# Vector-engine ordering in a four-layer GNN kernel: the first layer's final projection callbacks and the self-wait step counters of the later stages

A Trainium2 kernel in raw Bass, reviewed for correctness before it was run.

## The reference

~~~python
import numpy as np
import jax
import jax.numpy as jnp
def _softmax(x, axis=-1):
    return jax.nn.softmax(x, axis=axis)
def _gelu(x):
    return jax.nn.gelu(x, approximate=True)
def _silu(x):
    return jax.nn.silu(x)
def _sigmoid(x):
    return jax.nn.sigmoid(x)
def _layernorm(x, axis=-1, eps=1e-05):
    m = jnp.mean(x, axis=axis, keepdims=True)
    v = jnp.var(x, axis=axis, keepdims=True)
    return (x - m) / jnp.sqrt(v + eps)
def _scatter_add(tgt, idx, src, axis=0):
    return tgt.at[idx].add(src)
def _segment_sum(src, seg, n):
    return jax.ops.segment_sum(src, seg, n)
kernel_name = 'mk_gnn_preln_d4_gnn_r8_87a4b0'
def setup_inputs(seed: int=0):
    np.random.seed(seed)
    _w = jnp.asarray
    def _rec_inputs():
        import jax
        import jax.numpy as jnp
        _gk = jax.random.key(seed)
        x = -0.000202 + 1 * jax.random.normal(jax.random.fold_in(_gk, 1), (12500, 64), jnp.float32)
        _s = jax.random.randint(jax.random.fold_in(_gk, 2), (100000,), 0, 12500, jnp.int32)
        _d = jax.random.randint(jax.random.fold_in(_gk, 3), (100000,), 0, 12500, jnp.int32)
        _loop = jnp.arange(12500, dtype=jnp.int32)
        src = jnp.concatenate([_s, _d, _loop])
        dst = jnp.concatenate([_d, _s, _loop])
        _o = jnp.argsort(dst, stable=True)
        src = src[_o]
        dst = dst[_o]
        edge_attr_32 = -5.16925e-05 + 1.00005 * jax.random.normal(jax.random.fold_in(_gk, 12), (212500, 32), jnp.float32)
        edge_weight = jax.random.uniform(jax.random.fold_in(_gk, 14), (212500,), jnp.float32, 0.0, 0.999999)
        node_vec1 = 0.0014194 + 1.00024 * jax.random.normal(jax.random.fold_in(_gk, 15), (12500, 1), jnp.float32)
        return (x, src, dst, edge_attr_32, edge_weight, node_vec1)
    x, src, dst, edge_attr_32, edge_weight, node_vec1 = _rec_inputs()
    def _L0_gnn_setup():
        import jax, jax.numpy as jnp
        import numpy as np
        N_NODES = 12500
        N_EDGES = 200000
        IN_CH = 64
        OUT_CH = 64
        key = jax.random.key(seed)
        ks = jax.random.split(key, 8)
        x = jax.random.normal(ks[0], (N_NODES, IN_CH), dtype=jnp.float32)
        edge_index = jax.random.randint(ks[1], (2, N_EDGES), 0, N_NODES, dtype=jnp.int64)
        edge_weight = jax.random.uniform(ks[2], (N_EDGES,), dtype=jnp.float32)
        s1 = 1.0 / np.sqrt(IN_CH)
        s2 = 1.0 / np.sqrt(2 * IN_CH)
        pool_w = jax.random.uniform(ks[3], (IN_CH, IN_CH), minval=-s1, maxval=s1, dtype=jnp.float32)
        pool_b = jax.random.uniform(ks[4], (IN_CH,), minval=-s1, maxval=s1, dtype=jnp.float32)
        final_w = jax.random.uniform(ks[5], (OUT_CH, 2 * IN_CH), minval=-s2, maxval=s2, dtype=jnp.float32)
        final_b = jax.random.uniform(ks[6], (OUT_CH,), minval=-s2, maxval=s2, dtype=jnp.float32)
        coef = jnp.float32(0.5)
        return {'x': x, 'edge_index': edge_index, 'edge_weight': edge_weight, 'pool_w': pool_w, 'pool_b': pool_b, 'final_w': final_w, 'final_b': final_b, 'coef': coef}
    _L0_gnn_all = _L0_gnn_setup()
    _L0_gnn_in = {k: v for k, v in _L0_gnn_all.items() if k in ('pool_w', 'pool_b', 'final_w', 'final_b', 'coef')}
    del _L0_gnn_all
    def _L1_gnn_setup():
        import jax, jax.numpy as jnp
        import numpy as np
        N = 12500
        E = 200000
        D = 64
        L = 4
        EPS = 1e-05
        key = jax.random.key(seed)
        k = jax.random.split(key, 4)
        x = jax.random.normal(k[0], (N, D), dtype=jnp.float32)
        edge_index = jax.random.randint(k[1], (2, E), 0, N, dtype=jnp.int32)
        Ws = jax.random.normal(k[2], (L, D, D), dtype=jnp.float32) * (1.0 / np.sqrt(D))
        bs = jnp.zeros((L, D), dtype=jnp.float32)
        ln_w = jnp.ones((L, D), dtype=jnp.float32)
        ln_b = jnp.zeros((L, D), dtype=jnp.float32)
        return {'x': x, 'edge_index': edge_index, 'Ws': Ws, 'bs': bs, 'ln_w': ln_w, 'ln_b': ln_b}
    _L1_gnn_all = _L1_gnn_setup()
    _L1_gnn_in = {k: v for k, v in _L1_gnn_all.items() if k in ('Ws', 'bs', 'ln_w', 'ln_b')}
    del _L1_gnn_all
    def _L2_gnn_setup():
        import jax, jax.numpy as jnp
        import numpy as np
        N = 6250
        E = 200000
        IN_DIM = 64
        OUT_DIM = 64
        key = jax.random.key(seed)
        ks = jax.random.split(key, 8)
        mu = jax.random.normal(ks[0], (N, IN_DIM), dtype=jnp.float32)
        x = jax.random.normal(ks[1], (N, 1), dtype=jnp.float32)
        edge_index = jax.random.randint(ks[2], (2, E), 0, N, dtype=jnp.int64)
        edge_w = jax.random.uniform(ks[3], (E,), dtype=jnp.float32)
        W1 = jax.random.normal(ks[4], (OUT_DIM, 1), dtype=jnp.float32) * (1.0 / 1.0)
        W2 = jax.random.normal(ks[5], (OUT_DIM, 1), dtype=jnp.float32) * (1.0 / 1.0)
        W3 = jax.random.normal(ks[6], (OUT_DIM, IN_DIM), dtype=jnp.float32) * (1.0 / np.sqrt(IN_DIM))
        W4 = jax.random.normal(ks[7], (OUT_DIM, 3 * OUT_DIM), dtype=jnp.float32) * (1.0 / np.sqrt(3 * OUT_DIM))
        return {'mu': mu, 'x': x, 'edge_index': edge_index, 'edge_w': edge_w, 'W1': W1, 'W2': W2, 'W3': W3, 'W4': W4}
    _L2_gnn_all = _L2_gnn_setup()
    _L2_gnn_in = {k: v for k, v in _L2_gnn_all.items() if k in ('W1', 'W2', 'W3', 'W4')}
    del _L2_gnn_all
    def _L3_gnn_setup():
        import jax, jax.numpy as jnp
        import numpy as np
        N_NODES = 12500
        N_EDGES = 400000
        EDGE_OUT = 32
        HID = 128
        NODE_OUT = 64
        N_GRAPHS = 16
        key = jax.random.key(seed)
        ks = jax.random.split(key, 9)
        x = jax.random.normal(ks[0], (N_NODES, 64), dtype=jnp.float32)
        edge_index = jax.random.randint(ks[1], (2, N_EDGES), 0, N_NODES, dtype=jnp.int64)
        edge_attr = jax.random.normal(ks[2], (N_EDGES, EDGE_OUT), dtype=jnp.float32)
        u = jax.random.normal(ks[3], (N_GRAPHS, 1), dtype=jnp.float32)
        batch = jnp.sort(jax.random.randint(ks[4], (N_NODES,), 0, N_GRAPHS, dtype=jnp.int64))
        d_in = 3 * EDGE_OUT + 1
        W1 = jax.random.normal(ks[5], (d_in, HID), dtype=jnp.float32) / np.sqrt(d_in)
        b1 = jnp.zeros((HID,), dtype=jnp.float32)
        W2 = jax.random.normal(ks[6], (HID, NODE_OUT), dtype=jnp.float32) / np.sqrt(HID)
        b2 = jnp.zeros((NODE_OUT,), dtype=jnp.float32)
        return {'x': x, 'edge_index': edge_index, 'edge_attr': edge_attr, 'u': u, 'batch': batch, 'W1': W1, 'b1': b1, 'W2': W2, 'b2': b2}
    _L3_gnn_all = _L3_gnn_setup()
    _L3_gnn_in = {k: v for k, v in _L3_gnn_all.items() if k in ('u', 'W1', 'b1', 'W2', 'b2')}
    del _L3_gnn_all
    return {'x': x, 'src': src, 'dst': dst, 'edge_attr_32': edge_attr_32, 'edge_weight': edge_weight, 'node_vec1': node_vec1, 'L0_gnn_pool_w': _L0_gnn_in['pool_w'], 'L0_gnn_pool_b': _L0_gnn_in['pool_b'], 'L0_gnn_final_w': _L0_gnn_in['final_w'], 'L0_gnn_final_b': _L0_gnn_in['final_b'], 'L0_gnn_coef': _L0_gnn_in['coef'], 'L1_gnn_Ws': _L1_gnn_in['Ws'], 'L1_gnn_bs': _L1_gnn_in['bs'], 'L1_gnn_ln_w': _L1_gnn_in['ln_w'], 'L1_gnn_ln_b': _L1_gnn_in['ln_b'], 'L2_gnn_W1': _L2_gnn_in['W1'], 'L2_gnn_W2': _L2_gnn_in['W2'], 'L2_gnn_W3': _L2_gnn_in['W3'], 'L2_gnn_W4': _L2_gnn_in['W4'], 'L3_gnn_u': _L3_gnn_in['u'], 'L3_gnn_W1': _L3_gnn_in['W1'], 'L3_gnn_b1': _L3_gnn_in['b1'], 'L3_gnn_W2': _L3_gnn_in['W2'], 'L3_gnn_b2': _L3_gnn_in['b2']}
def reference(x, src, dst, edge_attr_32, edge_weight, node_vec1, L0_gnn_pool_w, L0_gnn_pool_b, L0_gnn_final_w, L0_gnn_final_b, L0_gnn_coef, L1_gnn_Ws, L1_gnn_bs, L1_gnn_ln_w, L1_gnn_ln_b, L2_gnn_W1, L2_gnn_W2, L2_gnn_W3, L2_gnn_W4, L3_gnn_u, L3_gnn_W1, L3_gnn_b1, L3_gnn_W2, L3_gnn_b2):
    import jax
    import jax.numpy as jnp
    def _L0_gnn_ref(x, edge_index, edge_weight, pool_w, pool_b, final_w, final_b, coef):
        import jax, jax.numpy as jnp
        import numpy as np
        N_NODES = 12500
        N_EDGES = 200000
        IN_CH = 64
        OUT_CH = 64
        src, dst = (edge_index[0], edge_index[1])
        all_src = jnp.concatenate([src, dst], axis=0)
        all_dst = jnp.concatenate([dst, src], axis=0)
        mask = all_src != all_dst
        neighbors = jnp.concatenate([x[src], x[dst]], axis=0)
        ew = jnp.concatenate([edge_weight, edge_weight], axis=0)
        edge_features = neighbors * (1.0 + coef * ew[:, None])
        pooled = jax.nn.relu(edge_features @ pool_w.T + pool_b)
        pooled = jnp.where(mask[:, None], pooled, -jnp.inf)
        agg = jax.ops.segment_max(pooled, all_dst, num_segments=x.shape[0])
        agg = jnp.maximum(agg, 0.0)
        h = jnp.concatenate([x, agg], axis=-1)
        return jax.nn.relu(h @ final_w.T + final_b)
    def _L1_gnn_ref(x, edge_index, Ws, bs, ln_w, ln_b):
        import jax, jax.numpy as jnp
        import numpy as np
        N = 12500
        E = 200000
        D = 64
        L = 4
        EPS = 1e-05
        src, dst = (edge_index[0], edge_index[1])
        n = x.shape[0]
        deg = jnp.zeros((n,), x.dtype).at[dst].add(1.0) + 1.0
        dinv = jax.lax.rsqrt(deg)
        enorm = (dinv[src] * dinv[dst])[:, None]
        self_norm = (dinv * dinv)[:, None]
        h = x
        for l in range(Ws.shape[0]):
            hw = h @ Ws[l]
            agg = jnp.zeros_like(hw).at[dst].add(enorm * hw[src])
            agg = agg + self_norm * hw + bs[l]
            mean = jnp.mean(agg)
            var = jnp.mean(jnp.square(agg - mean))
            hn = ln_w[l] * (agg - mean) * jax.lax.rsqrt(var + EPS) + ln_b[l]
            h = jax.nn.relu(hn)
        return h
    def _L2_gnn_ref(mu, x, edge_index, edge_w, W1, W2, W3, W4):
        import jax, jax.numpy as jnp
        import numpy as np
        N = 6250
        E = 200000
        IN_DIM = 64
        OUT_DIM = 64
        relu = jax.nn.relu
        n_nodes = mu.shape[0]
        h_x = relu(x @ W1.T)
        h_e = relu(edge_w[:, None] @ W2.T)
        h_mu = relu(mu @ W3.T)
        dst = edge_index[1]
        src = edge_index[0]
        cat_feat = jnp.concatenate([h_x[dst], h_e, h_mu[dst]], axis=1)
        agg = jax.ops.segment_sum(cat_feat, src, num_segments=n_nodes)
        agg = relu(agg @ W4.T)
        return relu(h_x + h_mu + agg)
    def _L3_gnn_ref(x, edge_index, edge_attr, u, batch, W1, b1, W2, b2):
        import jax, jax.numpy as jnp
        import numpy as np
        N_NODES = 12500
        N_EDGES = 400000
        EDGE_OUT = 32
        HID = 128
        NODE_OUT = 64
        N_GRAPHS = 16
        N = x.shape[0]
        row = edge_index[0]
        seg_sum = jax.ops.segment_sum(edge_attr, row, num_segments=N)
        seg_max = jax.ops.segment_max(edge_attr, row, num_segments=N)
        cnt = jax.ops.segment_sum(jnp.ones((edge_attr.shape[0], 1), edge_attr.dtype), row, num_segments=N)
        seg_mean = seg_sum / jnp.maximum(cnt, 1.0)
        seg_max = jnp.where(cnt > 0, seg_max, 0.0)
        h = jnp.concatenate([seg_sum, seg_max, seg_mean, u[batch]], axis=1)
        h = jax.nn.relu(h @ W1 + b1)
        return h @ W2 + b2
    edge_index = jnp.stack([src, dst])
    batch0 = jnp.zeros((12500,), jnp.int32)
    h = jnp.maximum(_layernorm(x, axis=-1), 0.0)
    x = x + _L0_gnn_ref(h, edge_index, edge_weight, L0_gnn_pool_w, L0_gnn_pool_b, L0_gnn_final_w, L0_gnn_final_b, L0_gnn_coef)
    h = jnp.maximum(_layernorm(x, axis=-1), 0.0)
    x = x + _L1_gnn_ref(h, edge_index, L1_gnn_Ws, L1_gnn_bs, L1_gnn_ln_w, L1_gnn_ln_b)
    h = jnp.maximum(_layernorm(x, axis=-1), 0.0)
    x = x + _L2_gnn_ref(h, node_vec1, edge_index, edge_weight, L2_gnn_W1, L2_gnn_W2, L2_gnn_W3, L2_gnn_W4)
    h = jnp.maximum(_layernorm(x, axis=-1), 0.0)
    x = x + _L3_gnn_ref(h, edge_index, edge_attr_32, L3_gnn_u, batch0, L3_gnn_W1, L3_gnn_b1, L3_gnn_W2, L3_gnn_b2)
    return x
_drawn_inputs = setup_inputs
def setup_inputs(seed=0):
    import zlib
    import numpy as np
    out = dict(_drawn_inputs(seed))
    spreads = {'L1_gnn_bs': (0.0, 0.1),
     'L1_gnn_ln_w': (1.0, 0.2),
     'L1_gnn_ln_b': (0.0, 0.1),
     'L3_gnn_b1': (0.0, 0.746),
     'L3_gnn_b2': (0.0, 0.542)}
    factors = {'L0_gnn_pool_b': 5.498, 'L0_gnn_final_b': 2.762, 'L3_gnn_u': 7.386}
    for name, (base, spread) in spreads.items():
        noise = np.random.default_rng([zlib.crc32(name.encode()), seed]).standard_normal(out[name].shape)
        drawn = base * np.exp(spread * noise) if base else spread * noise
        out[name] = jnp.asarray(drawn.astype(out[name].dtype))
    for name, factor in factors.items():
        out[name] = (out[name] * factor).astype(out[name].dtype)
    return out
~~~

## The kernel before

This version passed the check below.

Parts that the change does not touch are left out, as marked.

~~~python
import concourse.bass as bass
from concourse import mybir
from contextlib import ExitStack
F32 = mybir.dt.float32
BF16 = mybir.dt.bfloat16
I32 = mybir.dt.int32
ALU = mybir.AluOpType
ACT = mybir.ActivationFunctionType
AX = mybir.AxisListType
D = 64
AD = 32
P = 128
GT = 7
KC = 4
CE = KC * P
RW = D + AD + 4
C_DST, C_WP, C_WN, C_SRC = 96, 97, 98, 99
D0 = RW - D
BIG = 3.4028234e38
SELF = 1e33
EPS = 1e-5
LAYERS = 4
def sizes(n_nodes, n_edges):
    nj = -(-n_nodes // (P * GT * 2)) * GT * 2
    tiles = -(-n_edges // (P * KC * 8)) * KC * 8
    return nj, tiles
def wait(eng, sem, value, turns=None):
    if isinstance(value, int):
        if value > 0:
            eng.wait_ge(sem, value)
        return
    eng.wait_ge(sem, value)
    if turns is not None:
        eng.sem_inc(turns, 1)
def gnn_kernel(nc, n_nodes, n_edges, a, out):
    NJ, TILES = sizes(n_nodes, n_edges)
    NP = NJ * P
    EP = TILES * P
    H = EP // 2
    NCH = TILES // (2 * KC)
    NIT = NCH // 4
    NG = NJ // GT
    GW = GT * D
    assert NP > n_nodes or EP == n_edges
    assert NJ <= P and NIT >= 2
    def dram(name, shape, dt):
        return nc.dram_tensor(name, shape, dt, kind="Internal").ap()
# ... lines 48 to 59 left out
    with ctx:
        def sb(name, shape, dt=F32):
            return ctx.enter_context(nc.sbuf_tensor(name, shape, dt))
        sems = {}
        def sem(name):
            if name not in sems:
                sems[name] = ctx.enter_context(nc.semaphore(name))
            return sems[name]
        X = sb("X", [P, NJ * D])
        Hn = sb("Hn", [P, NJ * D])
        T = sb("T", [P, NJ * D])
        AGB = sb("AG", [P, max(NJ * D, 3 * GT * P + 768, 3 * TILES + 8)])
        AG = AGB[:, 0:NJ * D]
        EA = sb("EA", [P, max(4 * TILES, NJ * D, 13 * CE + 8)])
        def v3(t, j0=0, n=NJ):
            return t[:, j0 * D:(j0 + n) * D].rearrange("p (j d) -> p j d", d=D)
        def group(t, g):
            return t[:, bass.ds(g * GW, GW)].rearrange("p (j d) -> p j d", d=D)
        s_q = EA[:, 0:TILES]
        pen_q = EA[:, TILES:2 * TILES]
        w_q = EA[:, 2 * TILES:3 * TILES]
        srcf_q = EA[:, 3 * TILES:4 * TILES]
        KEYS = AGB[:, 0:2 * (TILES + KC)].bitcast(BF16).rearrange("p (i t) -> p i t", i=4)
        dstf_q = AGB[:, 2 * (TILES + KC):2 * (TILES + KC) + TILES]
        SI = T[:, 0:TILES].bitcast(I32)
        DI = T[:, TILES:2 * TILES].bitcast(I32)
        tmp_i = dstf_q.bitcast(I32)
        G = sb("G", [P, 4, KC * P])
        M = sb("M", [P, 2, 2 * CE], BF16)
        L = sb("L", [P, 2, CE])
        S = sb("S", [P, 2, CE])
        R = sb("R", [P, 4, CE])
        RT = sb("RT", [P, 4, 8, RW])
        RTf = RT[:, :, :, :].rearrange("p s q r -> p (s q r)")
        Gs = RTf[:, 0:2 * CE].rearrange("p (s e) -> p s e", s=2)
        RD = RT[:, :, :, :].rearrange("p s q r -> p s (q r)")[:, :, 0:CE]
        IDX = sb("IDX", [P, 4, 8], I32)
        OH = sb("OH", [P, 2, 4, KC, P], BF16)
# ... lines 98 to 103 left out
        DX = Gf[:, 0:TILES + 1].bitcast(I32)
        MD = Rf[:, 0:TILES // 2].bitcast(BF16)
# ... lines 106 to 109 left out
        def ea(cols):
            o = off[0]
            off[0] += cols
            return EA[:, o:o + cols]
        KS = [ea(CE + 4) for _ in range(2)]
        MK = [ea(CE // 2).bitcast(BF16) for _ in range(2)]
        MP = [ea(CE) for _ in range(2)]
# ... lines 117 to 120 left out
        Z = sb("Z", [P, 2, GT * P])
        junk_look = Z[:, :, :].rearrange("p a b -> p (a b)")[:, 0:8 * P].rearrange("p (x k e) -> p x k e", x=2, k=KC)
        ZTs = Gf[:, 0:GT * P]
        DG = [AGB[:, i * GT * P:(i + 1) * GT * P] for i in range(2)]
        HS = AGB[:, 2 * GT * P:3 * GT * P]
# ... lines 126 to 128 left out
        CARG = L[:, 0, 0:GW]
        CR = sb("CR", [P, 2 * D])
        CR2 = sb("CR2", [P, D])
        def node(name, dt=F32):
            return sb(name, [P, NJ], dt)
        cnt = [node("cnt_dst"), node("cnt_src")]
        beg = [node("beg_dst"), node("beg_src")]
# ... lines 136 to 163 left out
        HC = sb("HC", [P, 4, P])
# ... lines 165 to 186 left out
        PS = ctx.enter_context(nc.psum_tensor("PS", [P, 8 * 512], F32))
        def bank(i, n=1):
            return PS[:, i * 512:(i + n) * 512]
        def bc(ap, shape):
            while len(ap.shape) < len(shape):
                ap = ap.unsqueeze(len(ap.shape))
            return ap.broadcast_to(shape)
        def rowbc(row, mid):
            return row.unsqueeze(1).broadcast_to([P, mid, row.shape[1]])
        def dbc(ap, n):
            return bass.AP(tensor=ap.tensor, offset=ap.offset, ap=[[0, n], [1, ap.shape[-1]]])
        runs64 = runs.rearrange("r (h d) -> (r h) d", d=D)
        runs_l064 = runs_l0.rearrange("r (h d) -> (r h) d", d=D)
# ... lines 200 to 202 left out
        W = {"params": 0}
        N1, N2, N3, N4, N8 = 0, NCH, 2 * NCH, 3 * NCH, 7 * NCH
        QA, QB, QC, QD, QE = 0, NG, 2 * NG, 6 * NG, 7 * NG
        ZF = 2 * GT * P
        FW = H * 2 * D // P
        NZ = -(-FW // ZF)
# ... lines 209 to 372 left out
        def _(pool):
            pool.iota(iota_i[:, :], [[1, P]], base=0, channel_multiplier=0).then_inc(sem("iota"), 1)
            pool.iota(pidx_i[:, :], [[0, 1]], base=0, channel_multiplier=1).then_inc(sem("iota"), 1)
            pool.iota(na[:, :].bitcast(I32), [[1, NJ]], base=0, channel_multiplier=NJ).then_inc(sem("iota"), 1)
            def gather_pass(used, n0, name, done, tables):
                wait(pool, sem("table_out"), tables, sem("pool_turns"))
# ... lines 379 to 445 left out
        def _(pe):
            def fwd(i, src, n, arrived, value):
                wait(pe, arrived, value)
                wait(pe, sem("pt_free"), n - 1)
                for k in range(KC):
                    t = pe.transpose(bank(i % 2)[:, k * P:(k + 1) * P], src[:, k * P:(k + 1) * P], ident[:, :])
                return t.then_inc(sem("fwd"), 1)
            def back(i, n, r):
                wait(pe, sem("scanned"), n + 1)
# ... lines 455 to 458 left out
            def project(K, rhs, n0):
                def step(n, s):
# ... lines 461 to 465 left out
                    wait(pe, sem("zts_ready"), n + 1)
                    wait(pe, sem("zo_used"), n)
                    for k in range(GT):
                        t = pe.matmul(bank(2)[:, k * D:(k + 1) * D], ZTs[0:K, k * P:(k + 1) * P], rhs, start=True, stop=True)
# ... lines 470 to 533 left out
            HB = 2 * NCH
# ... lines 535 to 557 left out
            def key_col(i, q):
                return RT[:, i, q, C_SRC:C_SRC + 1].broadcast_to([P, P])
            def fwd2(it, i):
                wait(pe, sem(f"fill_in{i}"), it * 16 + 16)
# ... lines 562 to 645 left out
            with pe.Fori(1, NG // 2) as g:
                mlp(g * 2, 0)
                mlp(g * 2 + 1, 1)
            project(2 * D, finalw[:, :], QB)
            def total(col, n):
                wait(pe, sem("part_sum"), n)
# ... lines 652 to 662 left out
        def _(act):
# ... lines 664 to 692 left out
            wait(act, sem("w4_act"), 3)
            act.sem_inc(sem("w4_copied"), 1)
            root(1)
            project(D, QA)
# ... lines 697 to 769 left out
            def out3(it, i, c, first, uses):
# ... lines 771 to 784 left out
                wait(act, sem("r2_half"), c * 2 + 2)
                act.sem_inc(sem("r2_ready"), 1)
            for i in range(4):
                step3(0, i, True)
# ... lines 789 to 802 left out
            with act.Fori(1, NG) as g:
                mlp(g)
            project(2 * D, QB)
            root(3)
            with act.Fori(0, LAYERS) as l:
# ... lines 808 to 818 left out
        def _(dve):
            order = [0]
            def then(ins):
                order[0] += 1
                ins.then_inc(sem("dve_order"), 1)
                dve.wait_ge(sem("dve_order"), order[0])
            class Steps:
                def __init__(self, name, base):
                    self.sem, self.base, self.k = sem(name), base, 0
                def __call__(self, ins):
                    self.k += 1
                    ins.then_inc(self.sem, 1)
                    dve.wait_ge(self.sem, self.base + self.k)
            def f3(t):
                return t.rearrange("p (j d) -> p j d", d=D)
            wait(dve, sem("iota"), 3)
            then(dve.tensor_copy(iota_f[:, :], iota_i[:, :]))
# ... lines 836 to 844 left out
            then(dve.memset(HC[:, :, :], 0.0))
            dve.sem_inc(sem("consts"), 1)
            dve.sem_inc(sem("hist_zero"), 1)
            wait(dve, sem("params"), W["params"])
            for i in range(2):
                dve.tensor_scalar(w12r[:, 2 * i:2 * i + 1], w12c[:, i:i + 1], 0.0, None, ALU.max)
                then(dve.tensor_scalar(w12r[:, 2 * i + 1:2 * i + 2], w12c[:, i:i + 1], -1.0, 0.0, ALU.mult, ALU.max))
            dve.sem_inc(sem("w12_ready"), 1)
            dve.tensor_tensor(MD, DX[:, 1:TILES + 1], DX[:, 0:TILES], ALU.is_equal).then_inc(sem("md_ready"), 1)
            def norm(n):
# ... lines 855 to 861 left out
                then(dve.reciprocal(nd[:, :], na[:, :]))
                then(dve.scalar_tensor_tensor(v3(Hn), v3(Hn), 0.0, bc(nd[:, :], [P, NJ, D]), ALU.max, ALU.mult))
            norm(1)
            then(dve.memset(KEYS, 0.0))
# ... lines 866 to 874 left out
            then(dve.tensor_scalar(pen_q, pen_q, -SELF, None, ALU.mult))
            dve.tensor_scalar(vpos[:, :], vin[:, :], 0.0, None, ALU.max)
            then(dve.tensor_scalar(vneg[:, :], vin[:, :], -1.0, 0.0, ALU.mult, ALU.max))
            wait(dve, sem("same_dst"), 16)
            def project(n0, make, post):
# ... lines 880 to 883 left out
                def consume(g):
                    n = g + n0
                    wait(dve, sem("zo"), n + 1)
                    post(g).then_inc(sem("zo_used"), 1)
                produce(0, 0)
                produce(1, 1)
# ... lines 890 to 899 left out
                consume(NG - 1)
                wait(dve, sem("zo_used"), n0 + NG, sem("dve_turns"))
            def z3(s, K):
                return Z[:, s, 0:GT * K].rearrange("p (j d) -> p j d", d=K)
            zo = f3(bank(2)[:, 0:GW])
            project(QA, lambda g, s: dve.tensor_scalar(z3(s, D), group(Hn, g), 1.0, None, ALU.mult),
                    lambda g: dve.tensor_scalar(group(T, g), zo, 1.0, None, ALU.mult))
            dve.sem_inc(sem("t_ready"), 1)
            dve.memset(Z[:, :, :], 0.0).then_inc(sem("zeroed"), 1)
            def onehots(q, s, h, digits):
# ... lines 910 to 914 left out
            def scan(i, n, data, op0, op1, first=False, name="scanned"):
                mask = M[:, i // 2, (i % 2) * CE:(i % 2 + 1) * CE]
                init = 0.0 if first else S[:, 1 - i % 2, CE - 1:CE]
                return dve.tensor_tensor_scan(S[:, i % 2, :], mask, data, init, op0, op1)
            def masks_there(it, i, done):
                if i % 2 == 0:
# ... lines 921 to 931 left out
            def scan1(it, i, first):
# ... lines 933 to 936 left out
                wait(dve, sem("scanned"), n)
                scan(i, n, L[:, i % 2, :], ALU.mult, ALU.max, first).then_inc(sem("scanned"), 1)
            def step1(it, i, first):
                c = it * 4 + i
# ... lines 941 to 954 left out
            for i in range(2):
                then(dve.tensor_tensor_scan(HC[0:NJ, 2 + i, :], ones[0:NJ, :], HC[0:NJ, i, :], 0.0, ALU.mult, ALU.add))
                then(dve.tensor_copy(hoff[0:NJ, i:i + 1], HC[0:NJ, 2 + i, P - 1:P]))
            dve.sem_inc(sem("row_sums"), 1)
            wait(dve, sem("row_offs"), 1)
            then(dve.tensor_copy(hoff[0:NJ, :], bank(6)[0:NJ, 0:2]))
# ... lines 961 to 965 left out
            def row_of(dst, e, w):
                then(dve.tensor_scalar(w, e, float(H), float(-(2 * H - 1)), ALU.is_ge, ALU.mult))
                then(dve.scalar_tensor_tensor(w, e, 2.0, w, ALU.mult, ALU.add))
                return w
            for i in range(2):
                then(dve.tensor_scalar(has[i][:, :], cnt[i][:, :], 1.0, None, ALU.min))
                then(dve.tensor_tensor(na[:, :], beg[i][:, :], cnt[i][:, :], ALU.add))
                then(dve.tensor_scalar(nb[:, :], na[:, :], float(H), None, ALU.is_gt))
                then(dve.scalar_tensor_tensor(span[i][:, :], beg[i][:, :], float(H), nb[:, :], ALU.is_lt, ALU.mult))
                then(dve.tensor_scalar(na[:, :], na[:, :], -1.0, 0.0, ALU.add, ALU.max))
                row_of(None, na[:, :], nb[:, :])
                then(dve.tensor_copy(endrow[i][:, :], nb[:, :]))
# ... lines 978 to 980 left out
            then(dve.tensor_copy(begrow[:, :], nb[:, :]))
            dve.sem_inc(sem("rows_ready"), 1)
            then(dve.tensor_scalar(nb[:, :], cnt[1][:, :], 1.0, None, ALU.max))
            then(dve.reciprocal(rcnt[:, :], nb[:, :]))
            then(dve.tensor_scalar(pen2[:, :], span[1][:, :], BIG, -BIG, ALU.mult, ALU.add))
# ... lines 986 to 988 left out
            HB = 2 * NCH
# ... lines 990 to 999 left out
                for k in range(KC):
                    t = dve.scalar_tensor_tensor(junk_rank[:, x, k, :], bank(4)[:, k * P:(k + 1) * P],
                                                 RT[:, i, x * KC + k, C_SRC:C_SRC + 1], earlier[:, :],
                                                 ALU.is_equal, ALU.mult, accum_out=inr[:, x, k:k + 1])
                t.then_inc(sem("ranked"), 1)
            def look(h, i, x):
                wait(dve, sem("lookups"), h + 1)
                for k in range(KC):
                    t = dve.scalar_tensor_tensor(junk_look[:, x, k, :], bank(6 + x)[:, k * P:(k + 1) * P],
                                                 1.0, OH[:, x, 1, k, :],
                                                 ALU.mult, ALU.mult, accum_out=lku[:, x, k:k + 1])
                t.then_inc(sem("looked"), 1)
            def pos(it, i):
                c = it * 4 + i
                wait(dve, sem("looked"), c * 2 + 2)
                wait(dve, sem("ranked"), c * 2 + 2)
                if not isinstance(it, int):
                    wait(dve, sem(f"scattered{i}"), it * 128)
                dve.tensor_tensor(IDX[:, i, :], inr[:, :, :].rearrange("p x k -> p (x k)"),
                                  lku[:, :, :].rearrange("p x k -> p (x k)"), ALU.add).then_inc(sem("pos_ready"), 1)
            def scan2(it, i, first):
                n = it * 4 + i + N2
                wait(dve, sem("fwd"), n + 1)
                masks_there(it, i, NIT)
                wait(dve, sem("back2"), it * 4 + i - 1)
                wait(dve, sem("scanned"), n)
                scan(i, n, bank(0), ALU.mult, ALU.add, first).then_inc(sem("scanned"), 1)
                wait(dve, sem("scanned"), n + 1)
                dve.sem_inc(sem("pt_free"), 1)
            def message(it, i):
                c = it * 4 + i
                q = c * 8
                wait(dve, sem("back2"), c + 1)
                if not isinstance(it, int):
                    wait(dve, sem(f"scattered{i}"), it * 128)
                m = RT[:, i, :, 0:D]
                dve.tensor_tensor(m, bank(1).rearrange("p (q d) -> p q d", d=D),
                                  bc(s_q[:, bass.ds(q, 8)], [P, 8, D]), ALU.mult).then_inc(sem("msg_scaled"), 1)
                wait(dve, sem("msg_scaled"), c + 1)
                dve.tensor_tensor(m, m, bc(pen_q[:, bass.ds(q, 8)], [P, 8, D]), ALU.add).then_inc(sem("msg_ready"), 1)
            def step2(it, i):
                c = it * 4 + i
                h = c * 2
                onehots2(c * 8 + KC, 1, h + 1)
                wait(dve, sem("pay_ready"), c + 1)
                wait(dve, sem("pos_ready"), c)
                ranks(h, i, 0)
                scan2(it, i, isinstance(it, int) and i == 0)
                look(h, i, 0)
                onehots2(c * 8 + 2 * KC, 0, h + 2)
                ranks(h + 1, i, 1)
                message(it, i)
                look(h + 1, i, 1)
                pos(it, i)
            wait(dve, sem("fill_zero"), 16 * NZ)
            onehots2(0, 0, 0)
            for i in range(4):
                step2(0, i)
            with dve.Fori(1, NIT) as it:
                for i in range(4):
                    step2(it, i)
            for i in range(4):
                wait(dve, sem(f"scattered{i}"), NIT * 128)
            then(dve.memset(KS[0][:, 0:1], -1.0))
            def step3(it, i, first):
                c = it * 4 + i
                s = i % 2
                start = first and i == 0
                wait(dve, sem("ks_ready"), c + 1)
                wait(dve, sem("ks_carry"), c)
                wait(dve, sem("mp_ready"), c - 1)
                if not first or i >= 2:
                    wait(dve, sem(f"same_src{s}"), (c - i + i // 2 * 2) * 16)
                wait(dve, sem("scanned"), c + N3 - 1)
                dve.tensor_tensor(MK[s], KS[s][:, 1:CE + 1], KS[s][:, 0:CE], ALU.is_equal).then_inc(sem("mk_ready"), 1)
                wait(dve, sem(f"rec_in{i}"), it * 64 + 64)
                if not first or i >= 2:
                    wait(dve, sem(f"dst_out{s}"), (c - i + i // 2 * 2) * 8)
                dve.tensor_copy(IDX[:, s, :], RD[:, i, :].rearrange("p (q d) -> p q d", d=D)[:, :, C_DST - D0]).then_inc(sem("dst_ready"), 1)
                wait(dve, sem("mk_ready"), c + 1)
                wait(dve, sem("rec_used"), c + 1)
                wait(dve, sem("back3"), 2 * c - 2)
                wait(dve, sem("scan2"), c)
                dve.tensor_tensor_scan(S2[s], MK[s], bank(2 + 5 * s), 0.0 if start else S2[1 - s][:, CE - 1:CE],
                                       ALU.mult, ALU.add).then_inc(sem("scan2"), 1)
                wait(dve, sem("l3r"), c + 1)
                wait(dve, sem("back"), c + N3 - NCH - 1)
                wait(dve, sem("scanned"), c + N3)
                dve.tensor_tensor_scan(S[:, s, :], MK[s], L[:, s, :], 0.0 if start else S[:, 1 - s, CE - 1:CE],
                                       ALU.mult, ALU.max).then_inc(sem("scanned"), 1)
                wait(dve, sem("mp_ready"), c + 1)
                wait(dve, sem("scan3"), c)
                dve.tensor_tensor_scan(S3[s], MP[s], bank(2 + 5 * s), 0.0 if start else S3[1 - s][:, CE - 1:CE],
                                       ALU.add, ALU.max).then_inc(sem("scan3"), 1)
            for i in range(4):
                step3(0, i, True)
            with dve.Fori(1, NIT) as it:
                for i in range(4):
                    step3(it, i, False)
            for i in range(2):
                wait(dve, sem(f"runs_e_out{i}"), 8 * NCH)
                wait(dve, sem(f"same_src{i}"), 16 * NCH)
                wait(dve, sem(f"dst_out{i}"), 8 * NCH)
            wait(dve, sem("carry"), 16)
            K3 = 3 * AD + 1
            A0, W0 = AD - 4, AD + 1
            u36 = t1.rearrange("p (j d) -> p j d", d=36)
            s36 = t2.rearrange("p (j d) -> p j d", d=36)
            m32 = t3.rearrange("p (j d) -> p j d", d=AD)
            def gather3(g, s, per, base):
                j = g * GT
                dg = DG[s].rearrange("p (j d) -> p j d", d=P)
                z = Z[:, s, 0:GT * K3].rearrange("p (j d) -> p j d", d=K3)
                hs = has[1][:, bass.ds(j, GT)]
                sp_ = span[1][:, bass.ds(j, GT)]
                step = Steps("l3_order", base)
                wait(dve, sem(f"dends{s}"), per)
                step(dve.tensor_tensor(u36, rowbc(CR[:, A0:D], GT), bc(sp_, [P, GT, 36]), ALU.mult))
                step(dve.tensor_tensor(s36, dg[:, :, A0:D], bc(hs, [P, GT, 36]), ALU.mult))
                step(dve.tensor_tensor(s36, s36, u36, ALU.add))
                wait(dve, sem("z3t"), g - 1)
                dve.tensor_tensor(wsum[:, bass.ds(j, GT), :], s36[:, :, W0:W0 + 2], bc(hs, [P, GT, 2]), ALU.mult)
                dve.tensor_tensor(z[:, :, 0:AD], s36[:, :, 0:AD], bc(hs, [P, GT, AD]), ALU.mult)
                dve.tensor_tensor(z[:, :, 2 * AD:3 * AD], s36[:, :, 0:AD], bc(rcnt[:, bass.ds(j, GT)], [P, GT, AD]), ALU.mult)
                dve.tensor_scalar(z[:, :, 3 * AD:K3], bc(ucol[:, 0:1], [P, GT, 1]), 1.0, None, ALU.mult)
                step(dve.tensor_tensor(m32, rowbc(CR[:, D + A0:D + A0 + AD], GT), bc(pen2[:, bass.ds(j, GT)], [P, GT, AD]), ALU.add))
                step(dve.tensor_tensor(m32, m32, dg[:, :, D + A0:D + A0 + AD], ALU.max))
                step(dve.tensor_tensor(z[:, :, AD:2 * AD], m32, bc(hs, [P, GT, AD]), ALU.mult))
                assert step.k == 6
                dve.sem_inc(sem("z3_ready"), 1)
                dve.sem_inc(sem("d_used"), 1)
            def store3(g):
                wait(dve, sem("o3"), g + 1)
                dve.tensor_tensor(group(L3O, g), zo, rowbc(b2[:, :], GT), ALU.add).then_inc(sem("l3_done"), 1)
            gather3(0, 0, 16 * GT, 0)
            gather3(1, 1, 16 * GT, 6)
            store3(0)
            with dve.Fori(1, NG // 2) as g:
                gather3(g * 2, 0, g * (16 * GT) + 16 * GT, g * 12)
                store3(g * 2 - 1)
                gather3(g * 2 + 1, 1, g * (16 * GT) + 16 * GT, g * 12 + 6)
                store3(g * 2)
            store3(NG - 1)
            wait(dve, sem("l3_done"), NG)
            dve.sem_inc(sem("carry_used"), 1)
            def pool0(g, s, it):
                j = g * GT
                ga, gb = group(AG, g), group(T, g)
                step = Steps("l0_order", g * 7)
                cc = f3(CARG)
                for t, src, i, row in ((ga, 0, 0, CR[:, 0:D]), (gb, 1, 1, CR2[:, :])):
                    step(dve.tensor_tensor(cc, rowbc(row, GT), bc(span[i][:, bass.ds(j, GT)], [P, GT, D]), ALU.mult))
                    step(dve.tensor_tensor(t, t, bc(has[i][:, bass.ds(j, GT)], [P, GT, D]), ALU.mult))
                    step(dve.tensor_tensor(t, t, cc, ALU.max))
                z = z3(s, 2 * D)
                dve.tensor_scalar(z[:, :, 0:D], group(Hn, g), 1.0, None, ALU.mult)
                step(dve.tensor_tensor(z[:, :, D:2 * D], ga, gb, ALU.max))
                return dve.sem_inc
            wait(dve, sem("carry"), 48)
            for s in range(2):
                wait(dve, sem(f"ends{s}"), 16 * GT * NG)
            def make_b(g, s):
                pool0(g, s, None)
                return Now(dve)
            class Now:
                def __init__(self, eng):
                    self.eng = eng
                def then_inc(self, s, n):
                    self.eng.sem_inc(s, n)
            def post_b(g):
                cc = f3(CARG)
                step = Steps("l0_post", g * 3)
                step(dve.tensor_tensor(cc, zo, rowbc(fb[:, :], GT), ALU.add))
                step(dve.tensor_scalar(cc, cc, 0.0, None, ALU.max))
                step(dve.tensor_tensor(group(X, g), group(X, g), cc, ALU.add))
                return Now(dve)
            project(QB, make_b, post_b)
            dve.sem_inc(sem("carry_used"), 1)
            norm(3)
            dve.sem_inc(sem("h_ready"), 1)
            def gather_pass(n0, done):
                def step(it, i, first):
                    n = it * 4 + i + n0
                    wait(dve, sem("fwd"), n + 1 - NCH)
                    masks_there(it, i, done)
                    wait(dve, sem("back"), n - 1 - NCH)
                    wait(dve, sem("scanned"), n)
                    scan(i, n, bank(i % 2), ALU.mult, ALU.add, first and i == 0).then_inc(sem("scanned"), 1)
                    wait(dve, sem("scanned"), n + 1)
                    dve.sem_inc(sem("pt_free"), 1)
                for i in range(4):
                    step(0, i, True)
                with dve.Fori(1, NIT) as it:
                    for i in range(4):
                        step(it, i, False)
            def ends_sum(g, s, per, i, base, rest):
                j = g * GT
                ga, cc = group(AG, g), f3(CARG)
                step = Steps("ends_order", base)
                wait(dve, sem(f"ends{s}"), per)
                step(dve.tensor_tensor(cc, rowbc(CR[:, 0:D], GT), bc(span[i][:, bass.ds(j, GT)], [P, GT, D]), ALU.mult))
                step(dve.tensor_tensor(ga, ga, bc(has[i][:, bass.ds(j, GT)], [P, GT, D]), ALU.mult))
                step(dve.tensor_tensor(ga, ga, cc, ALU.add))
                rest(g, ga, step)
                return step.k
            with dve.Fori(0, LAYERS) as l:
                wait(dve, sem("layer_in"), l * 64 + 64, sem("dve_turns"))
                project(QC + l * NG,
                        lambda g, s: dve.tensor_scalar(z3(s, D), group(Hn, g), 1.0, None, ALU.mult),
                        lambda g: dve.tensor_tensor(group(T, g), zo, bc(dinv[:, bass.ds(g * GT, GT)], [P, GT, D]), ALU.mult))
                dve.sem_inc(sem("t_ready"), 1)
                gather_pass(N4 + l * NCH, (l + 2) * NIT)
                wait(dve, sem("carry"), l * 16 + 64, sem("dve_turns"))
                def rest(g, ga, step):
                    j = g * GT
                    step(dve.tensor_tensor(ga, ga, group(T, g), ALU.add))
                    step(dve.tensor_tensor(ga, ga, bc(dinv[:, bass.ds(j, GT)], [P, GT, D]), ALU.mult))
                    step(dve.tensor_tensor(ga, ga, rowbc(lrows[:, 0, :], GT), ALU.add))
                    step(dve.tensor_tensor(ga, ga, bc(valid[:, bass.ds(j, GT)], [P, GT, D]), ALU.mult))
                    step(dve.tensor_reduce(gsum[:, bass.ds(g, 1)], ga, AX.XY, ALU.add))
                with dve.Fori(0, NG // 2) as g:
                    per = (g + l * (NG // 2)) * (16 * GT) + 16 * GT * (NG + 1)
                    k = ends_sum(g * 2, 0, per, 0, (g + l * (NG // 2)) * 16, rest)
                    k = ends_sum(g * 2 + 1, 1, per, 0, (g + l * (NG // 2)) * 16 + 8, rest)
                    assert k == 8
                dve.sem_inc(sem("carry_used"), 1)
                step = Steps("layer_order", l * 10)
                scale = 1.0 / (n_nodes * D)
                dve.tensor_reduce(st[:, 0:1], gsum[:, :], AX.X, ALU.add).then_inc(sem("part_sum"), 1)
                wait(dve, sem("total"), l * 2 + 1)
                step(dve.tensor_scalar(st[:, 2:3], bank(4)[:, 0:1], scale, None, ALU.mult))
                dve.scalar_tensor_tensor(v3(Hn), v3(AG), st[:, 2:3], bc(valid[:, :], [P, NJ, D]),
                                         ALU.subtract, ALU.mult).then_inc(sem("dev_ready"), 1)
                wait(dve, sem("sq_done"), l + 1)
                dve.sem_inc(sem("part_sum"), 1)
                wait(dve, sem("total"), l * 2 + 2)
                dve.tensor_scalar(st[:, 3:4], bank(4)[:, 0:1], scale, EPS, ALU.mult, ALU.add).then_inc(sem("var_ready"), 1)
                wait(dve, sem("std_ready"), l + 1)
                step(dve.reciprocal(st[:, 5:6], st[:, 4:5]))
                step(dve.tensor_scalar(lnwr[:, :], lrows[:, 1, :], st[:, 5:6], None, ALU.mult))
                step(dve.tensor_tensor(v3(Hn), v3(Hn), rowbc(lnwr[:, :], NJ), ALU.mult))
                step(dve.tensor_tensor(v3(Hn), v3(Hn), rowbc(lrows[:, 2, :], NJ), ALU.add))
                step(dve.tensor_scalar(Hn[:, :], Hn[:, :], 0.0, None, ALU.max))
                for _ in range(4):
                    step(Now(dve))
                dve.sem_inc(sem("h_ready"), 1)
            then(dve.tensor_tensor(X[:, :], X[:, :], Hn[:, :], ALU.add))
            norm(4)
            project(QD, lambda g, s: dve.tensor_scalar(z3(s, D), group(Hn, g), 1.0, None, ALU.mult),
                    lambda g: dve.tensor_scalar(group(AG, g), zo, 0.0, None, ALU.max))
            def make_e(g, s):
                z = z3(s, D + 2)
                j = g * GT
                dve.tensor_scalar(z[:, :, 0:1], vpos[:, bass.ds(j, GT)].unsqueeze(2), 1.0, None, ALU.mult)
                dve.tensor_scalar(z[:, :, 1:2], vneg[:, bass.ds(j, GT)].unsqueeze(2), 1.0, None, ALU.mult)
                return dve.tensor_scalar(z[:, :, 2:D + 2], group(AG, g), 1.0, None, ALU.mult)
            project(QE, make_e, lambda g: dve.tensor_scalar(group(T, g), zo, 1.0, None, ALU.mult))
            dve.sem_inc(sem("t_ready"), 1)
            then(dve.tensor_tensor(v3(Hn), bc(vin[:, :], [P, NJ, D]), rowbc(w1row[:, :], NJ), ALU.mult))
            then(dve.scalar_tensor_tensor(Hn[:, :], Hn[:, :], 0.0, AG[:, :], ALU.max, ALU.add))
            wait(dve, sem("table_out"), 16 * (LAYERS + 2))
            then(dve.tensor_tensor(v3(T), bc(wsum[:, :, 0], [P, NJ, D]), rowbc(rcd[:, 0, :], NJ), ALU.mult))
            then(dve.tensor_tensor(v3(AG), bc(wsum[:, :, 1], [P, NJ, D]), rowbc(rcd[:, 1, :], NJ), ALU.mult))
            then(dve.tensor_tensor(T[:, :], T[:, :], AG[:, :], ALU.add))
            dve.sem_inc(sem("he_ready"), 1)
            gather_pass(N8, 6 * NIT)
            wait(dve, sem("carry"), 16 * (LAYERS + 4))
            def rest2(g, ga, step):
                step(dve.tensor_tensor(ga, ga, group(T, g), ALU.add))
                step(dve.scalar_tensor_tensor(ga, ga, 0.0, group(Hn, g), ALU.max, ALU.add))
                step(dve.scalar_tensor_tensor(ga, ga, 0.0, group(X, g), ALU.max, ALU.add))
                step(dve.tensor_tensor(group(X, g), ga, group(L3O, g), ALU.add))
                step(Now(dve))
            base = LAYERS * NG * 8
            with dve.Fori(0, NG // 2) as g:
                per = g * (16 * GT) + 16 * GT * (3 * NG + 1)
                ends_sum(g * 2, 0, per, 1, g * 16 + base, rest2)
                ends_sum(g * 2 + 1, 1, per, 1, g * 16 + (base + 8), rest2)
            dve.sem_inc(sem("x_ready"), 1)
def ends_layer(pool, l, sem, dst, rows, idx, NG, GT):
    for g in range(NG):
        s = g % 2
        wait(pool, sem(f"ends{s}"), (l * (NG // 2) + (NG + g // 2)) * (16 * GT), sem("pool_turns"))
        for k in range(GT):
            j = g * GT + k
            pool.indirect_dma_start(dst[:, j * D:(j + 1) * D], None, rows,
                                    bass.IndirectOffsetOnAxis(ap=idx[:, j:j + 1], axis=0)).then_inc(sem(f"ends{s}"), 16)
def kernel(**inputs):
    import numpy as np
    import concourse.bacc as bacc
    from concourse.bass_utils import run_bass_kernel_spmd as run
    i = {k: np.asarray(v) for k, v in inputs.items()}
    n, e = i["x"].shape[0], i["src"].shape[0]
    NJ, TILES = sizes(n, e)
    NP, EP = NJ * P, TILES * P
    def pad(x, rows, value=0):
        return np.concatenate([x, np.full((rows - x.shape[0],) + x.shape[1:], value, x.dtype)])
    def chunked(x):
        return np.ascontiguousarray(x.reshape(2, TILES // (2 * KC), KC, P).transpose(3, 1, 2, 0).reshape(P, TILES))
    src, dst = pad(i["src"], EP, NP - 1), pad(i["dst"], EP, NP - 1)
    w4_t = i["L2_gnn_W4"].T
    arrays = {
        "x": pad(i["x"], NP), "src_q": chunked(src), "dst_q": chunked(dst),
        "dst_ext": np.concatenate([np.full(1, -1, dst.dtype), dst])[None],
        "ew_q": chunked(pad(i["edge_weight"], EP)), "attr": pad(i["edge_attr_32"], EP),
        "v": pad(i["node_vec1"], NP), "poolw_t": i["L0_gnn_pool_w"].T, "pool_b": i["L0_gnn_pool_b"][:, None],
        "finalw_t": i["L0_gnn_final_w"].T, "final_b": i["L0_gnn_final_b"][None],
        "coef": i["L0_gnn_coef"].reshape(1, 1), "ws": i["L1_gnn_Ws"].reshape(-1, D),
        "bs": i["L1_gnn_bs"], "lnw": i["L1_gnn_ln_w"], "lnb": i["L1_gnn_ln_b"],
        "w1": i["L2_gnn_W1"], "w2": i["L2_gnn_W2"], "w3_t": i["L2_gnn_W3"].T, "w4_t": w4_t,
        "u": i["L3_gnn_u"][0:1], "l3w1": i["L3_gnn_W1"], "l3b1": i["L3_gnn_b1"][:, None],
        "l3w2": i["L3_gnn_W2"], "l3b2": i["L3_gnn_b2"][None],
    }
    arrays = {k: np.ascontiguousarray(v) for k, v in arrays.items()}
    nc = bacc.Bacc("TRN2", target_bir_lowering=False, num_devices=1)
    aps = {k: nc.dram_tensor(f"in_{k}", v.shape, mybir.dt.from_np(v.dtype), kind="ExternalInput").ap()
           for k, v in arrays.items()}
    out = nc.dram_tensor("out_x", (NP, D), F32, kind="ExternalOutput").ap()
    gnn_kernel(nc, n, e, aps, out)
    r = run(nc, [{f"in_{k}": v for k, v in arrays.items()}], core_ids=[0])
    return r.results[0]["out_x"][:n]
~~~

## The change

The change removes redundant self-waits from the Vector engine's program. The two callbacks of the first GNN layer's final projection now return their last instruction, so `project` hangs its `z_ready`-style or `zo_used` increment on real work; the callbacks no longer wait for it and then raise the semaphore from the sequencer. Reuse of the shared scratch `CARG` is ordered by one wait on `zo_used`. The padding steps made with the `Now` helper are dropped, and the counter strides become 6, 2, 6 and 7.

~~~diff
--- before.py
+++ after.py
@@ -1141,39 +1141,30 @@
                 store3(g * 2)
             store3(NG - 1)
             wait(dve, sem("l3_done"), NG)
             dve.sem_inc(sem("carry_used"), 1)
-            def pool0(g, s, it):
+            def make_b(g, s):
                 j = g * GT
                 ga, gb = group(AG, g), group(T, g)
-                step = Steps("l0_order", g * 7)
+                step = Steps("l0_order", g * 6)
                 cc = f3(CARG)
+                dve.wait_ge(sem("zo_used"), g + (QB - 1))
                 for t, src, i, row in ((ga, 0, 0, CR[:, 0:D]), (gb, 1, 1, CR2[:, :])):
                     step(dve.tensor_tensor(cc, rowbc(row, GT), bc(span[i][:, bass.ds(j, GT)], [P, GT, D]), ALU.mult))
                     step(dve.tensor_tensor(t, t, bc(has[i][:, bass.ds(j, GT)], [P, GT, D]), ALU.mult))
                     step(dve.tensor_tensor(t, t, cc, ALU.max))
                 z = z3(s, 2 * D)
                 dve.tensor_scalar(z[:, :, 0:D], group(Hn, g), 1.0, None, ALU.mult)
-                step(dve.tensor_tensor(z[:, :, D:2 * D], ga, gb, ALU.max))
-                return dve.sem_inc
+                return dve.tensor_tensor(z[:, :, D:2 * D], ga, gb, ALU.max)
             wait(dve, sem("carry"), 48)
             for s in range(2):
                 wait(dve, sem(f"ends{s}"), 16 * GT * NG)
-            def make_b(g, s):
-                pool0(g, s, None)
-                return Now(dve)
-            class Now:
-                def __init__(self, eng):
-                    self.eng = eng
-                def then_inc(self, s, n):
-                    self.eng.sem_inc(s, n)
             def post_b(g):
                 cc = f3(CARG)
-                step = Steps("l0_post", g * 3)
+                step = Steps("l0_post", g * 2)
                 step(dve.tensor_tensor(cc, zo, rowbc(fb[:, :], GT), ALU.add))
                 step(dve.tensor_scalar(cc, cc, 0.0, None, ALU.max))
-                step(dve.tensor_tensor(group(X, g), group(X, g), cc, ALU.add))
-                return Now(dve)
+                return dve.tensor_tensor(group(X, g), group(X, g), cc, ALU.add)
             project(QB, make_b, post_b)
             dve.sem_inc(sem("carry_used"), 1)
             norm(3)
             dve.sem_inc(sem("h_ready"), 1)
@@ -1222,9 +1213,9 @@
                     k = ends_sum(g * 2, 0, per, 0, (g + l * (NG // 2)) * 16, rest)
                     k = ends_sum(g * 2 + 1, 1, per, 0, (g + l * (NG // 2)) * 16 + 8, rest)
                     assert k == 8
                 dve.sem_inc(sem("carry_used"), 1)
-                step = Steps("layer_order", l * 10)
+                step = Steps("layer_order", l * 6)
                 scale = 1.0 / (n_nodes * D)
                 dve.tensor_reduce(st[:, 0:1], gsum[:, :], AX.X, ALU.add).then_inc(sem("part_sum"), 1)
                 wait(dve, sem("total"), l * 2 + 1)
                 step(dve.tensor_scalar(st[:, 2:3], bank(4)[:, 0:1], scale, None, ALU.mult))
@@ -1239,10 +1230,8 @@
                 step(dve.tensor_scalar(lnwr[:, :], lrows[:, 1, :], st[:, 5:6], None, ALU.mult))
                 step(dve.tensor_tensor(v3(Hn), v3(Hn), rowbc(lnwr[:, :], NJ), ALU.mult))
                 step(dve.tensor_tensor(v3(Hn), v3(Hn), rowbc(lrows[:, 2, :], NJ), ALU.add))
                 step(dve.tensor_scalar(Hn[:, :], Hn[:, :], 0.0, None, ALU.max))
-                for _ in range(4):
-                    step(Now(dve))
                 dve.sem_inc(sem("h_ready"), 1)
             then(dve.tensor_tensor(X[:, :], X[:, :], Hn[:, :], ALU.add))
             norm(4)
             project(QD, lambda g, s: dve.tensor_scalar(z3(s, D), group(Hn, g), 1.0, None, ALU.mult),
@@ -1268,14 +1257,13 @@
                 step(dve.tensor_tensor(ga, ga, group(T, g), ALU.add))
                 step(dve.scalar_tensor_tensor(ga, ga, 0.0, group(Hn, g), ALU.max, ALU.add))
                 step(dve.scalar_tensor_tensor(ga, ga, 0.0, group(X, g), ALU.max, ALU.add))
                 step(dve.tensor_tensor(group(X, g), ga, group(L3O, g), ALU.add))
-                step(Now(dve))
             base = LAYERS * NG * 8
             with dve.Fori(0, NG // 2) as g:
                 per = g * (16 * GT) + 16 * GT * (3 * NG + 1)
-                ends_sum(g * 2, 0, per, 1, g * 16 + base, rest2)
-                ends_sum(g * 2 + 1, 1, per, 1, g * 16 + (base + 8), rest2)
+                ends_sum(g * 2, 0, per, 1, g * 14 + base, rest2)
+                ends_sum(g * 2 + 1, 1, per, 1, g * 14 + (base + 7), rest2)
             dve.sem_inc(sem("x_ready"), 1)
 def ends_layer(pool, l, sem, dst, rows, idx, NG, GT):
     for g in range(NG):
         s = g % 2
~~~

## The check

The check is the build for the chip, then a run in the instruction-level simulator with its race detector on. The run must end, and the outputs must be finite and agree with the reference within bounds. The ways it can end:

A. it passes
B. a data race: two accesses to the same memory (SBUF, PSUM or DRAM) that nothing orders, a PSUM bank conflict among them
C. a semaphore race: a wait that different increments can meet, or an increment or clear that is not ordered with a wait and can change what the wait sees
D. deadlock or hang: instructions wait on each other for ever, whether the build finds the cycle, the simulator stops, or the run times out
E. NaN or inf turns up in an output or on the way
F. wrong values: finite, but they differ from the reference by more than the check allows
G. a read of memory that was never written or still holds another tile's data, or an access out of bounds
H. the build refuses the kernel: no space, an operand or instruction that the hardware rules do not allow, or a check of the builder such as low-precision accumulation
I. the chip stops the program with an error

## The review, before the run

Sizes: 12500 nodes give `NJ` = 98 and `NG` = 14, so `QA` = 0 and `QB` = 14.

**Step counters.** A wrong stride would either hang or let a wait pass early.
- `l0_order`: three steps for each of two tables make 6 per group, and the base is `g * 6`. The last max is no longer a step.
- `l0_post`: two steps, base `g * 2`.
- `layer_order`: the steps are `st[:, 2:3]`, the reciprocal, `lnwr`, two passes over `Hn`, and the max. That is 6, base `l * 6`. The instructions on `dev_ready`, `var_ready` and `part_sum` use their own semaphores.
- `ends_order`: the layers keep 3 + 5 = 8 steps, guarded by `assert k == 8`, and end at 4·14·8 = 448 = `base`. `ends_sum` with `rest2` now has 3 + 4 = 7, with bases `g * 14 + base` and `g * 14 + (base + 7)`. These are contiguous and end at 546.

**`cc` (`CARG`), shared by `make_b` and `post_b`.**
- `make_b` then `post_b`: the last read of `cc` in `make_b` is step 6, which is waited for before `post_b` overwrites it.
- `post_b` then `make_b`: the final add into `X` reads `cc` and now carries `zo_used`. `make_b` waits `g + (QB - 1)`. Group 0 needs 13 and group 1 needs 14, and QA already left 14. Group 2 needs 15, which is `consume(0)`. In general group g needs `consume(g - 2)`.
- `post_b` then `post_b`: the tail probably runs `consume(12)` and then `consume(13)` with no `make_b` between. `consume(13)` first waits `zo` at n + 1. The Tensor engine's matmul for that n waits `wait(pe, sem("zo_used"), n)`, so it follows the add of group 12. The order holds through the Tensor engine.

**Deadlock.** The new wait is safe only if `consume(g - 2)` is issued before `produce(g)`. The middle of `project` is not shown. Its visible start is `produce(0, 0)`, `produce(1, 1)`, and its end is `consume(NG - 1)`. `gather3`/`store3` has the same frame and interleaves store(0), gather(2), store(1), gather(3). Under that order the threshold equals the increments already issued. If the consumes lagged by one more group, group 2 would hang. This is the place that deserves the least trust.

**Z slots.** The max is no longer waited for on the Vector engine. Its completion increment releases the transposes, as in every other `project` call. The preceding `tensor_scalar` into columns 0:D relies on in-order completion, as `make_e` already did. The max reads `ga` and `gb` after steps 3 and 6, both waited for. Reuse of a slot goes through the wait in `produce`, unchanged.

**AG, T, Hn and X after the projection.** `wait(dve, sem("zo_used"), n0 + NG, ...)` needs 28, hence every `X` add. `consume(13)` also waits for a matmul that depends on the last max. `norm(3)` and `sem_inc(sem("carry_used"))` therefore follow all reads of `AG`, `T` and `Hn`, and all writes of `X`.

**PSUM bank 2.** The only read of `zo` is the first step of `post_b`, waited for before `zo_used` rises. The next matmul cannot meet it.

**Semaphore discipline.** All visible increments of `zo_used` come from Vector instructions in program order, and each new wait asks for no more than has been issued. The old code mixed in sequencer increments; the new one does not.

**Removal of `Now`.** Its visible users were `make_b`, `post_b`, the layer padding and `rest2`, and all are edited. Helpers hidden above its definition, such as `project` and `norm`, were already called before the class existed, so they cannot use it. No visible line on another engine waits on the renumbered counters.

**End of layer and end of kernel.** `h_ready` and `x_ready` still follow a waited step, the final max on `Hn` and the final write of `X`. The dropped padding steps touched no data.

**Numerics, shapes, dtypes.** The arithmetic instructions and their operands are unchanged.

Chances: A 0.91, B 0.02, C 0.01, D 0.04, E 0.002, F 0.01, G 0.002, H 0.005, I 0.001.

Forecast: A

## The result

The version passed the check.

## Why

The run shows that this version ends, raises no race and gives values within bounds. The reasons below come from reading the printed lines. Each "would" is not run.

**Threshold of the new wait.** `NG` is 14 and `QB` is 14. After `consume(k)` of this projection `zo_used` stands at 15 + k. The line `dve.wait_ge(sem("zo_used"), g + (QB - 1))` asks group g for g + 13, which is the count left by `consume(g - 2)`. Groups 0 and 1 ask for 13 and 14, both reached by the first projection.

In the pipelined order `produce(0)`, `produce(1)`, `consume(0)`, `produce(2)`, `consume(1)`, group 2 asks for 15 and `consume(0)` has given it. A threshold one higher would stop group 1 at 15, before any consume of this projection. The Vector engine would then wait for its own later instruction.

A threshold one lower would leave no printed wait between the latest add into `X`, which reads `cc`, and the next group's first multiply, which overwrites `cc`. That add is no longer a `step`.

**`cc` in the other directions.** From `make_b` to `post_b`, the last reader of `cc` is step 6, `step(dve.tensor_tensor(t, t, cc, ALU.max))`, and it is waited for. Under the pipelined order the last two consumes are adjacent. There `consume(13)` waits `zo` at 28, and the matmul behind that count passes `wait(pe, sem("zo_used"), n)` with n = 27. The count 27 is the add of group 12.

**Increments moved onto the work.** `make_b` and `post_b` return their last instruction, so the increment comes with its completion. In `make_b`, the max and the `tensor_scalar` before it write different columns of `z`. Only the max carries the increment, a form that `make_e` already had in the version that passed. Returning an earlier instruction from `make_b` could have let the Tensor engine read columns D:2D too soon.

**Strides.** `Steps` waits with `wait_ge` for `base + k`, so base and step count must agree: a base too high hangs, and one too low lets a wait pass early.
- `l0_order` has six steps and base `g * 6`.
- `l0_post` has two steps and base `g * 2`.
- `layer_order` has six steps and base `l * 6`.
- `ends_order` ends the layers at 4·14·8 = 448, which is `base`. `ends_sum` with `rest2` now makes seven steps per group, with bases `g * 14 + base` and `g * 14 + (base + 7)`.

Keeping `g * 16` beside the new `base` and `base + 7`, after dropping the padding step, would hang the second trip of that loop. It would wait for 448 + 17 = 465 after only 14 + 1 = 15 new increments.

**What follows the projection.** `wait(dve, sem("zo_used"), n0 + NG, sem("dve_turns"))` needs 28, so every add into `X` is complete before `carry_used` is raised and `norm(3)` starts.

**Not settled.** The middle of `project` is left out, with whatever frees a slot of `Z`. The pipelined order is inferred from its printed start and end and from the `gather3`/`store3` frame. The pass fits that order but does not display it. No run here measures whether fewer waits made the kernel faster.

## On a chip

A run on a chip is not shown, so the time saved and the behaviour with fewer waits between Vector instructions remain open there. The Trainium skill's page "VectorE: DVE Perf Modes" says that the drain after a Vector instruction does not make a same-engine read after a write safe; by the printed code, the read-after-write pairs in the changed callbacks still have a semaphore between them. Nothing shown tests that on silicon.

## The review in hindsight

The forecast was right. The deciding step was the arithmetic on the new wait: "Group 2 needs 15, which is `consume(0)`. In general group g needs `consume(g - 2)`." Together with the pass through the Tensor engine for the two adjacent consumes at the end, it closed, under the inferred order of `project`, both the race on `cc` and the hang at the new wait. The recount of all four strides closed another way to hang.

The review correctly marked the hidden middle of `project` as its least trusted place, and it took the order from the matching frame of `gather3` and `store3`.

At least one sentence claims more than the printed lines allow. "Reuse of a slot goes through the wait in `produce`, unchanged" describes a wait among the lines left out. That the change does not touch `produce` can be seen; the wait itself is an inference and should have been marked as one.

## What to carry to other kernels

When a self-wait is removed from an instruction, list every later instruction that reuses its operands or those of the earlier instructions that the wait also covered, and find for each one the wait or explicit drain that now orders it. Where a counter's base is computed from the loop index, recount the steps per trip and change every stride and starting base together. For a new wait on a semaphore that the same engine raises, compare the threshold with the increments already issued at that point, for the first trips as well as for the general one. If one increment stands for several writes, it must not sit on an earlier one; check also that completion of the last implies completion of the others, which DMA queues do not always give.
